# A change to a kernel

A Trainium2 kernel in raw Bass. Each change is traced through the code before it is run; then its result is given, and at the end why.

## The inputs

From the reference program:

~~~python
kernel_name = 'mk_metaformer_d4_conv_nhwc256_r4_afb31f'
~~~

The reference program's inputs, by name, type and shape:

~~~text
x: float32 [16, 16, 16, 64]
L0_conv_w1: float32 [64]
L0_conv_b1: float32 [1]
L0_conv_w2: float32 [64]
L0_conv_b2: float32 [1]
L0_conv_w3: float32 [64]
L0_conv_b3: float32 [1]
L0_ffn_attention_mask: float32 [8, 1, 1, 1024]
L0_ffn_wr: float32 [64, 1]
L0_ffn_br: float32 [1]
L0_ffn_w1: float32 [64, 256]
L0_ffn_b1: float32 [256]
L0_ffn_w2: float32 [256, 64]
L0_ffn_b2: float32 [64]
L1_conv_om_kernel: float32 [3, 3, 64, 27]
L1_conv_om_bias: float32 [27]
L1_conv_kernel: float32 [576, 64]
L1_conv_bias: float32 [64]
L1_ffn_gate_w: float32 [64, 8]
L1_ffn_gate_b: float32 [8]
L1_ffn_W1: float32 [8, 64, 128]
L1_ffn_b1: float32 [8, 128]
L1_ffn_W2: float32 [8, 128, 64]
L1_ffn_b2: float32 [8, 64]
L2_conv_W: float32 [64, 64]
L2_ffn_router_w: float32 [8, 64]
L2_ffn_w1: float32 [8, 64, 64]
L2_ffn_b1: float32 [8, 64]
L2_ffn_w2: float32 [8, 64, 64]
L2_ffn_b2: float32 [8, 64]
L3_conv_w: float32 [64, 64, 3, 3]
L3_conv_b: float32 [64]
L3_conv_u1: complex64 [64, 1, 1, 1]
L3_conv_u2: complex64 [1, 64, 1, 1]
L3_conv_u3: complex64 [1, 1, 3, 1]
L3_ffn_Wr: float32 [64, 8]
L3_ffn_br: float32 [8]
L3_ffn_ln_g: float32 [8, 64]
L3_ffn_ln_b: float32 [8, 64]
L3_ffn_W1: float32 [8, 64, 256]
L3_ffn_b1: float32 [8, 256]
L3_ffn_W2: float32 [8, 256, 64]
L3_ffn_b2: float32 [8, 64]
~~~

## The kernel

This version passes the check below. Parts that the changes do not touch are left out, as marked.

~~~python
from contextlib import ExitStack
import concourse.bass as bass
from concourse import mybir
F32 = mybir.dt.float32
F32R = mybir.dt.float32r
BF16 = mybir.dt.bfloat16
I32 = mybir.dt.int32
ALU = mybir.AluOpType
ACT = mybir.ActivationFunctionType
AX = mybir.AxisListType
P = 128
C = 64
IMG = 16
NT = 4
BLK = NT * P
PIX = IMG * IMG
E = 8
NB = 8
TAPS = 9
KEEP = PIX // 2 - 1
# ... lines 21 to 32 left out
def metaformer(nc, a, out):
    ctx = ExitStack()
    with ctx:
        def sb(name, shape, dt=F32):
            return ctx.enter_context(nc.sbuf_tensor(name, shape, dt))
        def sem(name):
            return ctx.enter_context(nc.semaphore(name))
        banks = ctx.enter_context(nc.psum_tensor("banks", [P, 8, 512], F32))
        bank = [banks[:, i, :] for i in range(8)]
        X = sb("X", [P, NB * NT, C])
        V = [sb(f"V{u}", [P, NT, C]) for u in range(2)]
        XN = sb("XN", [P, NT, C])
        VT = [sb(f"VT{u}", [C, BLK]) for u in range(2)]
# ... lines 46 to 57 left out
        yt = sb("yt", [P, PIX])
# ... lines 59 to 62 left out
        ident = sb("ident", [P, P])
        identb = sb("identb", [P, P], BF16)
        ones = sb("ones", [P, PIX])
# ... lines 66 to 68 left out
        before = sb("before", [P, 2, PIX])
# ... lines 70 to 87 left out
        Ex = view(scratch, 4 * BLK, (NT, PIX))
# ... lines 89 to 93 left out
        junk = sb("junk", [P, PIX])
# ... lines 95 to 103 left out
        tmp = sb("tmp", [P, NT, C])
# ... lines 105 to 121 left out
        S = view(scratch, 0, (3, 2, BLK))
# ... lines 123 to 131 left out
        b2 = {3: sb("b2_3", [E, C]), 5: sb("b2_5", [E, C]), 7: sb("b2_7", [E, C])}
        wgrow = sb("wgrow", [E, C])
        lng = sb("lng", [E, 2, C])
        lngT = sb("lngT", [P, 2, E])
        hid = view(scratch, 0, (4, BLK))
        lg = sb("lg", [P, NT, E])
        ex = sb("ex", [P, NT, E])
        mx = sb("mx", [P, NT])
        sc = sb("sc", [P, NT, E])
        oh1 = sb("oh1", [P, NT, E])
        oh2 = sb("oh2", [P, NT, E])
        l2 = sb("l2", [P, NT, E])
        zz = sb("zz", [P, NT])
        cw = [sb(f"cw{u}", [P, NT, E]) for u in range(2)]
# ... lines 146 to 152 stand in the diff
        sim = [view(region, 2 * BLK * (2 + u), (2, BLK)) for u in range(2)]
        tval = [sb(f"tval{u}", [P, NT, C]) for u in range(2)]
        Ko = sb("Ko", [C, C, TAPS])
        Ki = sb("Ki", [C, TAPS, C])
        Ki_hi = sb("Ki_hi", [P, TAPS, C], F32R)
        Ki_lo = sb("Ki_lo", [P, TAPS, C], F32R)
        c6b = sb("c6b", [P, C])
        ct = sb("ct", [C, BLK])
        ubc = sb("ubc", [P, 3, 2])
        va = sb("va", [C, 2])
        vb = sb("vb", [C, 2])
        vc = sb("vc", [P, 2, 3])
        dc = sb("dc", [P, 2, 2, 3])
# ... lines 166 to 196 left out
        v_turned = sem("v_turned")
        vt_ready = sem("vt_ready")
# ... lines 199 to 234 left out
        hat_made = sem("hat_made")
        hb_ready = sem("hb_ready")
        hb_done = sem("hb_done")
        z_psum = sem("z_psum")
        z_copied = sem("z_copied")
        ht_psum = sem("ht_psum")
        ht_ready = sem("ht_ready")
        xr_psum = sem("xr_psum")
        xr_ready = sem("xr_ready")
        yr_psum = sem("yr_psum")
        s_ready = sem("s_ready")
        s_used = sem("s_used")
        e_psum = sem("e_psum")
# ... lines 248 to 253 stand in the diff
        ch_act = sem("ch_act")
        sig_ready = sem("sig_ready")
        stored = sem("stored")
        x_v = a["x"].rearrange("b h w c -> (b h w) c").rearrange("(t p) c -> p t c", p=P)
        out_v = out.rearrange("b h w c -> (b h w) c").rearrange("(t p) c -> p t c", p=P)
        def row(ap):
            return ap.rearrange("(o n) -> o n", o=1)
        def col(ap):
            return ap.rearrange("(n o) -> n o", o=1)
        def bcast(ap, n):
            return row(ap).to_broadcast([n, ap.shape[0]])
        first_loads = [
            (gbias[:, 0:1], bcast(a["L0_conv_b1"], P)), (gbias[:, 1:2], bcast(a["L0_conv_b2"], P)),
            (gbias[:, 2:3], bcast(a["L0_conv_b3"], P)), (gbias[:, 3:4], bcast(a["L0_ffn_br"], P)),
            (Ko[:], a["L3_conv_w"].rearrange("o i h w -> o i (h w)")),
            (va[:], a["u1"]), (vb[:], a["u2"]),
            (ubc[:].rearrange("p h r -> p (h r)"), bcast(a["u3"].rearrange("h r -> (h r)"), P)),
        ]
        loads = [
            (W2b[:], a["L0_ffn_w2"].rearrange("(n p) c -> p n c", p=P)),
            (b1b[:], a["L0_ffn_b1"].rearrange("(n p) -> p n", p=P)), (b2b[:], row(a["L0_ffn_b2"])),
            (omb[:], col(a["L1_conv_om_bias"])),
# ... lines 276 to 282 stand in the diff
            (b2[5][:], a["L2_ffn_b2"]),
            (c6b[:], bcast(a["L3_conv_b"], P)),
            (Wg[7][:], a["L3_ffn_Wr"]), (bg[7][:], bcast(a["L3_ffn_br"], P)),
            (lng[:, 0, :], a["L3_ffn_ln_g"]), (lng[:, 1, :], a["L3_ffn_ln_b"]),
            (W2[7][:].rearrange("h (e j) c -> h e j c", j=2), a["L3_ffn_W2"].rearrange("e (j h) c -> h e j c", j=2)),
            (b1[7][:].rearrange("h (e j) -> h e j", j=2), a["L3_ffn_b1"].rearrange("e (j h) -> h e j", j=2)),
            (b2[7][:], a["L3_ffn_b2"]),
            (W2[5][0:C, :, 0:C], a["L2_ffn_w2"].rearrange("(n v) h c -> v h n c", v=2)[0]),
            (W2[5][C:P, :, C:2 * C], a["L2_ffn_w2"].rearrange("(n v) h c -> v h n c", v=2)[1]),
        ]
        for rows in (slice(0, C), slice(C, P)):
            first_loads += [
                (gcol[rows, 0:1], col(a["L0_conv_w1"])), (gcol[rows, 1:2], col(a["L0_conv_w2"])),
                (gcol[rows, 2:3], col(a["L0_conv_w3"])), (gcol[rows, 3:4], a["L0_ffn_wr"]),
            ]
            loads += [
# ... lines 299 to 304 stand in the diff
                (W1[5][rows].rearrange("c n (v h) -> c (n v) h", v=2), a["L2_ffn_w1"].rearrange("e c h -> c e h")),
                (W1[7][rows].rearrange("c (e j) h -> c e (j h)", j=2), a["L3_ffn_W1"].rearrange("e c h -> c e h")),
            ]
        def trips(eng, s, body):
            with eng.Fori(0, NB // 2 - 1) as i:
                body(i, s, s, 0)
            body(NB // 2 - 1, s, s + 1, NB)
        ctx.enter_context(nc.allow_non_contiguous_dma(reason="small vectors onto partitions"))
        block = ctx.enter_context(nc.Block())
        OFFS_PAIR = 0
        TAP_PAIR = (1, 1, 0, 0, 1, 1, 0, 0, 1)
        LAST_PAIR = (1, 0, 1, 0, 1, 0, 1, 0, 1)
        Z_PAIR = (1, 0, 1, 0)
        def pair(p):
# ... lines 319 to 322 left out
        def _(sp):
            for b in range(2):
                sp.dma_start(X[:, NT * b:NT * b + NT, :], x_v[:, NT * b:NT * b + NT, :]).then_inc(first_loaded, 16)
            for dst, src in first_loads:
                sp.dma_start(dst, src).then_inc(first_loaded, 16)
            for b in range(2, NB):
                sp.dma_start(X[:, NT * b:NT * b + NT, :], x_v[:, NT * b:NT * b + NT, :]).then_inc(x_loaded, 16)
# ... lines 330 to 332 left out
            with sp.Fori(0, NB) as b:
                sp.wait_ge(block_done, b + (7 * NB + 1 + CREDIT))
                sp.dma_start(out_v[:, bass.ds(b * NT, NT), :], X[:, bass.ds(b * NT, NT), :]).then_inc(stored, 16)
            sp.wait_ge(stored, 16 * NB)
        @block.gpsimd
        def _(pool):
            steps = [0]
            def link(ins):
                steps[0] += 1
                ins.then_inc(pool_step, 1)
                pool.wait_ge(pool_step, steps[0])
# ... lines 344 to 351 left out
            pool.memset(ident[:], 0.0)
            link(pool.memset(spread[:], 0.0))
            link(pool.affine_select(out=ident[:], in_=ident[:], compare_op=ALU.not_equal, fill=1.0, base=0,
                                    pattern=[[-1, P]], channel_multiplier=1))
            link(pool.tensor_copy(identb[:], ident[:]))
            pool.memset(before[:], 1.0).then_inc(consts_ready, 1)
            pool.wait_ge(consts_ready, 1)
            link(pool.affine_select(out=before[:], in_=before[:], compare_op=ALU.is_gt, fill=0.0, base=0,
                                    pattern=[[P, 2], [-1, PIX]], channel_multiplier=1))
# ... lines 361 to 385 left out
            def mul(out, x, y):
                link(pool.tensor_tensor(out, x, y, ALU.mult))
# ... lines 388 to 391 left out
            def over(v, n, axis):
                w = v.rearrange("p (o h w) -> p o h w", o=1, h=1) if axis == 0 else v.rearrange("p (o h w) -> p o h w", o=1, w=1)
                return w.to_broadcast([P, n, 3, 3])
            mhw = Mm[:].rearrange("p r (h w) -> p r h w", h=3)
            cp4 = cp[:].rearrange("p a r (h w) -> p a r h w", h=3)
            def products(v, axis):
                for r2 in range(2):
                    ins = pool.tensor_tensor(cp4[:, :, r2], mhw, over(v[:, r2], 2, axis), ALU.mult)
# ... lines 400 to 405 left out
            def front():
# ... lines 407 to 411 left out
                for r2 in range(2):
                    d2 = dc[:, 0].rearrange("p r (h w) -> p r h w", h=1).to_broadcast([P, 2, 3, 3])
                    ins = pool.tensor_tensor(cp4[:, r2], d2, over(dc[:, 1, r2], 2, 1), ALU.mult)
# ... lines 415 to 425 left out
            def times_q(t):
                for r2 in range(2):
                    ins = pool.tensor_tensor(cp[0:C, r2], t[:, r2:r2 + 1, :].to_broadcast([C, 2, TAPS]), qv[0:C], ALU.mult)
# ... lines 429 to 450 left out
            def inverse(j, norm, scale):
                if scale is None:
                    link(pool.tensor_scalar(factor(11), norm, 1e-12, None, ALU.add))
                else:
                    link(pool.tensor_scalar(factor(11), norm, scale, 1e-12, ALU.mult, ALU.add))
                link(pool.tensor_tensor(factor(j), factor(11), minus1[:], ALU.pow))
            def seg3(n):
# ... lines 458 to 471 left out
                pool.tensor_scalar(Mm[:].rearrange("p r k -> p (r k)"), msum[:, 0:2 * TAPS], factor(10), None, ALU.mult)
                pool.tensor_scalar(vc[:, 0], dc[:, 1, 0], factor(3), None, ALU.mult)
                pool.tensor_scalar(vc[:, 1], dc[:, 1, 1], factor(3), -1.0, ALU.mult, ALU.mult)
                link(pool.tensor_scalar(va[:], au[:], scl[0:C, 9:10], None, ALU.mult))
# ... lines 476 to 480 left out
            link(pool.tensor_scalar(vb[:, 1:2], vb[:, 1:2], -1.0, None, ALU.mult))
# ... lines 482 to 486 left out
            def sigma():
# ... lines 488 to 492 left out
                pool.tensor_tensor(invsig[:], factor(0), factor(1), ALU.mult).then_inc(sig_ready, 1)
            def prep(b, s):
# ... lines 495 to 505 left out
            def body(i, s, s_next, wrap):
                for u in range(2):
# ... lines 508 to 514 left out
                    if u == 0:
                        prep(i * 2 + 2 - wrap, s_next)
                    elif not wrap:
                        prep(i * 2 + 3, s)
# ... lines 519 to 530 left out
            prep(0, 0)
            for s in range(8):
                prep(1, s)
# ... lines 534 to 537 left out
                    powers(MOE0[s])
                if s == 6:
                    sigma()
                trips(pool, s, body)
        @block.scalar
        def _(act):
            def copy_turned(dst, ready):
                for h in range(2):
                    ins = act.activation(dst.rearrange("c (m h n) -> c m h n", m=2, h=2)[:, :, h, :],
                                         bank[6][h * C:(h + 1) * C, 0:2 * P].rearrange("c (m n) -> c m n", m=2), ACT.Copy)
                ins.then_inc(ready, 1)
            def pad(b, s, u):
                act.wait_ge(vt_ready, b + (NB * s + 1))
                act.activation(VP[u][:, :, 1:IMG + 1, 1:IMG + 1],
# ... lines 552 to 558 stand in the diff
                if s in SPLIT0:
                    copy_turned(VS[u][0:C], hi_ready)
                if s in PADDED and padded:
                    pad(b, s, u)
            def slot1(n):
                act.wait_ge(ch_pe, n * 3 + 3)
                act.activation(T1[:], bank[6][0:C, 256:256 + 2 * TAPS].rearrange("p (k r) -> p r k", r=2),
                               ACT.Copy).then_inc(ch_act, 1)
            def slot2(n):
                act.wait_ge(ch_pe, n * 3 + 4)
                v = bank[6][0:C, 256:256 + 2 * TAPS].rearrange("p (k r) -> p r k", r=2)
                act.activation(U[:, 0, :], v[:, 1, :], ACT.Copy, scale=-1.0)
                act.activation(U[:, 1:3, :], v, ACT.Copy).then_inc(ch_act, 1)
            def slot3(n):
                act.wait_ge(ch_pe, n * 3 + 5)
                act.activation(msum[:], bank[6][:, 280:280 + 2 * TAPS + 4], ACT.Copy).then_inc(ch_act, 1)
            def prep_ahead(i, u, s, s_next, wrap):
                if u == 0 and s_next < 8:
                    prep(i * 2 + 2 - wrap, s_next, 0)
                elif u == 1 and not wrap:
                    prep(i * 2 + 3, s, 1)
            def gate_stage(i, s, s_next, wrap):
                for u in range(2):
                    b = i * 2 + u
                    act.wait_ge(a_bias, b + 1)
                    for t in range(NT):
                        ins = act.activation(Ex[:, t, :], bank[2 * u][:, (t // 2) * PIX:(t // 2 + 1) * PIX], ACT.Exp,
# ... lines 586 to 593 left out
                    prep_ahead(i, u, s, s_next, wrap)
# ... lines 595 to 601 left out
            def topk_stage(i, s, s_next, wrap):
                for u in range(2):
# ... lines 604 to 608 left out
                    prep_ahead(i, u, s, s_next, wrap)
# ... lines 610 to 612 left out
            def hats_start(b):
                act.wait_ge(om_ready, b + 1)
                om = pair(OFFS_PAIR)[:, 1, 0:P].rearrange("p (t f) -> p t f", t=NT)
                act.activation(offs[:], om[:, :, 0:2 * TAPS], ACT.Copy)
# ... lines 617 to 623 left out
            def hats_part(g, v, q):
                act.wait_ge(hat_ready, g + (q + 1))
                act.activation(HB[v][:].rearrange("p n (a r) -> p a n r", a=2)[:, :, :, IMG * q:IMG * q + IMG],
                               (hats if q == 0 else rest)[:], ACT.Copy).then_inc(hb_ready, 1)
            def z_out(g, v, t):
                act.wait_ge(z_psum, g + 1)
                act.activation(Z[v][:, t, :].rearrange("p (h n) -> p h n", h=2),
                               pair(Z_PAIR[t])[:, :, 0:TAPS * C // 2], ACT.Copy).then_inc(z_copied, 1)
            def ht_out(g, slot, taps):
                act.wait_ge(ht_psum, g + 1)
                act.activation(HT[:, slot, 0:taps, :].rearrange("r k n -> r (k n)"),
                               bank[7][0:HAT, 0:taps * BLK // 2].bitcast(BF16), ACT.Copy).then_inc(ht_ready, 1)
            def xr_out(n, k):
                act.wait_ge(xr_psum, n + 1)
                act.wait_ge(s_ready, n + 1)
                act.activation(XR[:, k % 3, :], bank[0][:, :], ACT.Copy).then_inc(xr_ready, 1)
            def deform_start(s):
# ... lines 641 to 645 left out
                prep(1, s, 1)
# ... lines 647 to 655 left out
            def deform_stage(i, s, s_next, wrap):
                for u in range(2):
# ... lines 658 to 678 left out
                    if u == 0:
                        prep(i * 2 + 2 - wrap, s_next, 0, padded=False)
                    elif not wrap:
                        prep(i * 2 + 3, s, 1, padded=False)
# ... lines 683 to 703 left out
            def expert_stage(i, s, s_next, wrap):
                per = MOE[s]
                for u in range(2):
                    m = i * 2 + (MOE0[s] + u)
                    for c in range(per):
# ... lines 709 to 711 left out
                        if c == 1:
                            act.wait_ge(cw_turned, m + 1)
                            act.activation(cwT[:], bank[6][0:E, :], ACT.Copy).then_inc(cwt_ready, 1)
                        if s in STEP0 and u == 0 and c == per - 2:
                            slot2(i + STEP0[s])
                    prep_ahead(i, u, s, s_next, wrap)
            def similarities(m, u):
                for j in range(2):
                    act.wait_ge(e_psum, m + (j + 1))
                    act.activation(relu[u][:, j, :], bank[2 * u + j][:, :], ACT.Relu).then_inc(relu_ready, 1)
                act.wait_ge(relu_ready, m + 2)
                act.activation(sim[u].rearrange("p m n -> p (m n)"), relu[u].rearrange("p m n -> p (m n)"),
                               ACT.Square).then_inc(sim_ready, 1)
            def attention_stage(i, s, s_next, wrap):
# ... lines 726 to 731 stand in the diff
                    prep_ahead(i, u, s, s_next, wrap)
            act.preload_act_table(ACT.Exp)
            slot2(-1)
            act.wait_ge(ch_pe, 2)
            act.activation(msum[:, 0:2 * TAPS], bank[6][:, 280:280 + 2 * TAPS], ACT.Copy).then_inc(ch_act, 1)
            prep(0, 0, 0)
            prep(1, 0, 1)
            trips(act, 0, gate_stage)
            act.preload_act_table(ACT.Gelu_apprx_tanh)
            prep(1, 1, 1)
            trips(act, 1, topk_stage)
            act.preload_act_table(ACT.Exp)
            deform_start(2)
            trips(act, 2, deform_stage)
            act.preload_act_table(ACT.Gelu)
            for s, stage in enumerate((expert_stage, attention_stage, expert_stage, conv_stage, expert_stage), 3):
                prep(1, s, 1)
# ... lines 749 to 752 left out
        def _(pe):
# ... lines 754 to 758 left out
            for k in range(TAPS):
                ins = pe.transpose(bank[k // 8][0:C, (k % 8) * C:(k % 8 + 1) * C], Ko[:, :, k], ident[0:C, 0:C])
            ins.then_inc(set_pe, 1)
            def later_weights():
                pe.wait_ge(w_loaded, 16 * len(loads))
                pe.transpose(bank[2][0:C, 0:E], wgrow[:], ident[0:E, 0:E])
                for j in range(2):
                    ins = pe.transpose(bank[2][0:C, E * (j + 1):E * (j + 2)], lng[:, j, :], ident[0:E, 0:E])
# ... lines 767 to 777 left out
            def contract(vec):
                m = bank[6][:, 280:280 + 2 * TAPS]
                pe.matmul(m, vec[:, 0:1].to_broadcast([C, P]), U[:, 0:2, :].rearrange("p r k -> p (r k)"),
                          start=True, stop=False)
                pe.matmul(m, vec[:, 1:2].to_broadcast([C, P]), U[:, 1:3, :].rearrange("p r k -> p (r k)"),
# ... lines 783 to 803 left out
            def turn_v(b, s, u):
                if s or not isinstance(b, int) or b:
                    pe.wait_ge(vt_ready, b + NB * s)
# ... lines 807 to 809 left out
                for m in range(2):
                    ins = pe.transpose(bank[6][:, m * P:(m + 1) * P], V[u][:, 2 * m:2 * m + 2, :].rearrange("p t c -> p (t c)"),
                                       ident[:])
                ins.then_inc(v_turned, 1)
            def turn_xn(b, s, u):
                if s == 7:
                    pe.wait_ge(xn_ready, b + 1)
                    pe.wait_ge(vt_ready, b + (NB * s + 1))
                    for m in range(2):
                        ins = pe.transpose(bank[6][:, m * P:(m + 1) * P], XN[:, 2 * m:2 * m + 2, :].rearrange("p t c -> p (t c)"),
                                           ident[:])
                    ins.then_inc(xn_turned, 1)
            def prep(b, s, u):
                turn_v(b, s, u)
                turn_xn(b, s, u)
            def prep_ahead(part, i, u, s, s_next, wrap):
                if u == 0 and s_next < 8:
                    part(i * 2 + 2 - wrap, s_next, 0)
                elif u == 1 and not wrap:
                    part(i * 2 + 3, s, 1)
# ... lines 830 to 840 left out
            def gate_start(s):
                pe.wait_ge(vt_ready, 1)
                gate_rows(0, 0)
                prep(1, s, 1)
            def gate_stage(i, s, s_next, wrap):
                for u in range(2):
                    b = i * 2 + u
                    pe.wait_ge(vt_ready, b + 2)
# ... lines 849 to 855 left out
                    prep_ahead(prep, i, u, s, s_next, wrap)
            def topk_stage(i, s, s_next, wrap):
                for u in range(2):
                    b = i * 2 + u
                    pe.wait_ge(vt_ready, b + (NB * s + 1))
# ... lines 861 to 865 left out
                    pe.wait_ge(vt_ready, b + (NB * s + 2))
# ... lines 867 to 877 left out
                    prep_ahead(prep, i, u, s, s_next, wrap)
            def window(u, m, k):
                return VP[u][:, m, k // 3:k // 3 + IMG, k % 3:k % 3 + IMG]
            def offsets(v):
                om = pair(OFFS_PAIR)[0:3 * TAPS, 0, :]
                for k in range(TAPS):
                    pe.matmul(om, OMK_hi[:, k, :], window(v, slice(0, 2), k), start=(k == 0), stop=False)
                    ins = pe.matmul(om, OMK_lo[:, k, :], window(v, slice(0, 2), k), start=False, stop=(k == TAPS - 1))
                ins.then_inc(omt_psum, 1)
            def turn_offsets():
                for t in range(NT):
                    ins = pe.transpose(pair(OFFS_PAIR)[:, 1, 32 * t:32 * t + 3 * TAPS], omt[:, t * P:(t + 1) * P],
                                       ident[0:3 * TAPS, 0:3 * TAPS])
                ins.then_inc(om_ready, 1)
            def turn_output(dst):
                for h in range(2):
                    ins = pe.transpose(dst.rearrange("p (m h c) -> p h m c", m=2, h=2)[:, h], yt[:, h * P:(h + 1) * P], ident[:])
# ... lines 895 to 913 left out
            def gather(n, k, v):
                pe.wait_ge(s_ready, n + 1 + 3)
                for h in range(2):
                    for m in range(2):
                        ins = pe.matmul(bank[1][m * C:(m + 1) * C, 0:PIX], Z[v][:, 2 * m + h, k * C:(k + 1) * C],
                                        S[:, k % 3, h, m * PIX:(m + 1) * PIX], start=(k == 0 and h == 0),
                                        stop=(k == TAPS - 1 and h == 1), skip_group_check=True)
                ins.then_inc(s_used, 1)
            def deform_start(s):
# ... lines 923 to 929 left out
                prep(1, s, 1)
# ... lines 931 to 947 left out
            def deform_stage(i, s, s_next, wrap):
                for u in range(2):
# ... lines 950 to 1004 left out
                    if u == 0:
                        prep(i * 2 + 2 - wrap, s_next, 0)
                    elif not wrap:
                        prep(i * 2 + 3, s, 1)
# ... lines 1009 to 1015 left out
                    pe.wait_ge(vt_ready, b + (NB * s + 3) if more else NB * s + NB + 1)
# ... lines 1017 to 1044 left out
                    turn_output(bank[1][:, PIX:2 * PIX])
                    if not wrap:
                        turn_offsets()
            def logits(m, s, u):
                for t in range(NT):
                    v = VT[u][:, t * P:(t + 1) * P] if s == 7 else tokens(u, t)
                    ins = pe.matmul(bank[7][:, E * t:E * (t + 1)], v, Wg[s][:], start=True, stop=True)
                ins.then_inc(logits_ready, 1)
            def expert_start(s):
                logits(MOE0[s], s, 0)
                prep(1, s, 1)
            def expert_stage(i, s, s_next, wrap):
                per = MOE[s]
                for u in range(2):
# ... lines 1059 to 1061 left out
                    if more:
                        pe.wait_ge(vt_ready, b + (NB * s + 2))
# ... lines 1064 to 1072 left out
                    def second(c):
# ... lines 1074 to 1076 left out
                        for t in range(NT):
                            if c == 0:
                                pe.wait_ge(y_used, i * (2 * NT) + (NT * (MOE0[s] + u) + t + 1))
                            tok = slice(t * P, (t + 1) * P)
# ... lines 1081 to 1090 left out
                    for c in range(per):
                        if c + 1 < per:
                            first(c + 1)
                        if c == 0:
                            pe.wait_ge(cw_ready, m + 1)
                            pe.wait_ge(xt_ready if s == 7 else vt_ready, b + (2 if s == 7 else NB * s + 2) if more
# ... lines 1097 to 1101 left out
                            for t in range(NT):
                                ins = pe.transpose(bank[6][0:E, t * P:(t + 1) * P], cw[u][:, t, :], ident[:])
                            ins.then_inc(cw_turned, 1)
                        if c or s not in STEP0:
                            second(c)
                        if c == BIAS_AT[s]:
                            pe.wait_ge(cwt_ready, m + 1)
                            pe.wait_ge(lg_ready, m + (2 if more else 1))
                            for t in range(NT):
                                ins = pe.matmul(bank[7][:, 256 + t * C:256 + (t + 1) * C], cwT[:, t * P:(t + 1) * P], b2[s][:],
                                                start=True, stop=True)
                            ins.then_inc(b2_ready, 1)
                        if s in STEP0 and u == 0 and c == per - 3:
                            pe.wait_ge(cwt_ready, m + 1)
                            slot2(i + STEP0[s])
                        if s in STEP0 and u == 0 and c == per - 2:
                            pe.wait_ge(ch_act, i * 3 + (3 * STEP0[s] + 4))
                        if c == per - 2:
# ... lines 1120 to 1135 stand in the diff
            def attention_stage(i, s, s_next, wrap):
                for u in range(2):
                    b = i * 2 + u
                    if u == 0 or not wrap:
                        pe.wait_ge(vt_ready, b + (NB * s + 2))
                        pe.wait_ge(tval_ready, b + 1)
                        pe.wait_ge(relu_ready, i * 4 + (2 * u + 2))
                        attention_products(1 - u)
# ... lines 1144 to 1157 stand in the diff
                    pe.wait_ge(vp_ready, b + (NB + 1))
                    pe.wait_ge(block_done, b + (NB * s + 1))
                    for k in range(TAPS):
                        for j, kernel in enumerate((Ki_hi, Ki_lo)):
                            ins = pe.matmul(bank[4 + u][0:C, :], kernel[:, k, :], window(u, slice(0, 2), k),
                                            start=(k == 0 and j == 0), stop=(k == TAPS - 1 and j == 1))
                    ins.then_inc(y_ready, 1)
                    prep_ahead(prep, i, u, s, s_next, wrap)
                    pe.wait_ge(yt_ready, b + (NB + 1))
                    pe.matmul(bank[2 + u][:, PIX:PIX + 1], ones[0:C, 0:P], ones[0:C, 0:1], start=True, stop=True)
                    for t in range(NT):
                        ins = pe.transpose(bank[2 + u][:, t * C:(t + 1) * C], ct[:, t * P:(t + 1) * P], ident[0:C, 0:C])
                    ins.then_inc(y_turned, 1)
            prep(0, 0, 0)
            for s, stage in enumerate((gate_stage, topk_stage, deform_stage, expert_stage, attention_stage,
# ... lines 1173 to 1183 left out
                else:
                    if s == 1:
                        later_weights()
                    prep(1, s, 1)
                trips(pe, s, stage)
        @block.vector
        def _(vec):
# ... lines 1191 to 1196 left out
            def link(ins):
                mark(ins)
                settle()
# ... lines 1200 to 1211 left out
            for j, k in enumerate((0, 2, 3)):
                w = gcol[:, k:k + 1].to_broadcast([P, P])
# ... lines 1214 to 1226 left out
            def later_weights():
# ... lines 1228 to 1230 left out
                for rows in (slice(0, C), slice(C, P)):
                    mark(vec.tensor_copy(Ki_hi[rows], Ki[:]))
# ... lines 1233 to 1237 left out
                for rows in (slice(0, C), slice(C, P)):
                    mark(vec.tensor_tensor(Ki_lo[rows], Ki[:], Ki_hi[0:C].bitcast(F32), ALU.subtract))
# ... lines 1240 to 1242 left out
                for rows in (slice(0, C), slice(C, P)):
                    mark(vec.tensor_copy(Wg[5][rows], bank[2][0:C, 0:E]))
                    mark(vec.tensor_copy(lngT[rows], bank[2][0:C, E:3 * E].rearrange("c (j e) -> c j e", j=2)))
# ... lines 1246 to 1249 left out
                for e in range(E):
                    w = W1[7][:, 2 * e:2 * e + 2, :]
                    mark(vec.tensor_scalar(w, w, lngT[:, 0, e:e + 1], None, ALU.mult))
# ... lines 1253 to 1257 left out
            def stats_of(src, eps, ready):
                for t in range(NT):
                    mark(vec.bn_stats(stats[:, t, :], src(t)))
                settle()
                for t in range(NT):
                    mark(vec.bn_aggr(moments[:, t, :], stats[:, t, :]))
                settle()
                vec.tensor_scalar(vareps[:], moments[:, :, 1], eps, None, ALU.add).then_inc(ready, 1)
            def prep_stats(b, s):
                if s == 0 and not isinstance(b, int):
                    vec.wait_ge(x_loaded, 16 * (NB - 2))
                stats_of(lambda t: X[:, bass.ds(b * NT + t, 1), :].rearrange("p o c -> p (o c)"), EPS_OF[s], var_ready)
            def prep_norm(b, s, u):
# ... lines 1271 to 1277 stand in the diff
                    vec.wait_ge(v_ready, b + (NB * s + 1))
                    stats_of(lambda t: V[u][:, t, :], EPS_T, var2_ready)
                    vec.wait_ge(rstd2_ready, b + 1)
                    if not isinstance(b, int) or b:
                        vec.wait_ge(xn_turned, b)
                    for t in range(NT):
                        ins = vec.tensor_scalar(XN[:, t, :], V[u][:, t, :], moments[:, t, 0:1], rstd[:, t:t + 1],
                                                ALU.subtract, ALU.mult)
                    ins.then_inc(xn_ready, 1)
            def prep_split(b, s, u):
                if s in SPLIT0:
                    vec.wait_ge(hi_ready, b + (SPLIT0[s] + 1))
                    for h in range(2):
# ... lines 1291 to 1293 left out
                    ins.then_inc(xt_ready if s == 7 else vt_ready, 1)
# ... lines 1295 to 1305 left out
            def xblock(b):
                return X[:, bass.ds(b * NT, NT), :]
            def gate_stage(i, s, s_next, wrap):
                for u in range(2):
                    b = i * 2 + u
                    rows = bank[2 * u][:, :].rearrange("p (m n) -> p m n", m=2)
                    vec.wait_ge(a_rows, b + 1)
                    mark(vec.tensor_reduce(rowmax[:], rows, AX.X, ALU.max))
                    mark(vec.tensor_reduce(rowmin[:], rows, AX.X, ALU.min))
# ... lines 1315 to 1318 left out
                    mark(vec.tensor_scalar(xb1[:], x1[:], gbias[:, 0:1], None, ALU.mult))
                    settle()
                    for m in range(2):
                        mark(vec.tensor_scalar(phi[:, 2 * m:2 * m + 2], x1[:, 2 * m:2 * m + 2], hi1[:, m:m + 1], None, ALU.mult))
                        mark(vec.tensor_scalar(plo[:, 2 * m:2 * m + 2], x1[:, 2 * m:2 * m + 2], lo1[:, m:m + 1], None, ALU.mult))
# ... lines 1324 to 1328 left out
                    for t in range(NT):
                        m = t // 2
                        mark(vec.scalar_tensor_tensor(junk[:], bank[2 * u + 1][:, m * PIX:(m + 1) * PIX], gbias[:, 2:3],
                                                      Ex[:, t, :], ALU.add, ALU.mult, accum_out=num[:, t:t + 1]))
                        settle()
                    link(vec.reciprocal(den[:], den[:]))
                    vec.tensor_tensor(feats[:], num[:], den[:], ALU.mult).then_inc(a_feat, 1)
# ... lines 1336 to 1338 left out
                    for t in range(NT):
                        xt = X[:, bass.ds(b * NT + t, 1), :].rearrange("p o c -> p (o c)")
                        ins = vec.scalar_tensor_tensor(xt, V[u][:, t, :], gate[:, t:t + 1], xt, ALU.mult, ALU.add)
# ... lines 1342 to 1346 left out
            def topk_stage(i, s, s_next, wrap):
                for u in range(2):
# ... lines 1349 to 1351 left out
                    for t in range(NT):
                        mark(vec.scalar_tensor_tensor(Ex[:, t, 0:P], wrow[:, t * P:(t + 1) * P], 1.0, ident[:],
                                                      ALU.mult, ALU.mult, accum_out=wcol[:, t:t + 1]))
                    ahead(prep_stats, i, u, s, s_next, wrap)
                    settle()
                    for t in range(NT):
                        w = wrow[:, (t // 2) * PIX:(t // 2 + 1) * PIX]
                        mark(vec.scalar_tensor_tensor(Ex[:, t, :], w, wcol[:, t:t + 1], ones[:], ALU.is_gt, ALU.mult,
                                                      accum_out=above[:, t:t + 1]))
                    settle()
                    for t in range(NT):
                        w = wrow[:, (t // 2) * PIX:(t // 2 + 1) * PIX]
                        mark(vec.scalar_tensor_tensor(Ex[:, t, :], w, wcol[:, t:t + 1], before[:, t % 2, :], ALU.is_equal,
                                                      ALU.mult, accum_out=tied[:, t:t + 1]))
                    settle()
                    link(vec.tensor_tensor(above[:], above[:], tied[:], ALU.add))
                    mark(vec.scalar_tensor_tensor(coef[:], above[:], float(KEEP), wcol[:], ALU.is_lt, ALU.mult))
                    link(vec.tensor_tensor(XV[:], xblock(b), V[u][:], ALU.add))
# ... lines 1370 to 1372 left out
                    link(vec.tensor_tensor(tmp[:], bank[4 + u][:, 0:NT * C].rearrange("p (t c) -> p t c", t=NT),
                                           coef[:].rearrange("p (t o) -> p t o", o=1).to_broadcast([P, NT, C]), ALU.mult))
                    vec.tensor_tensor(xblock(b), XV[:], tmp[:], ALU.add).then_inc(block_done, 1)
# ... lines 1376 to 1378 left out
            def hats_distances(b):
                vec.wait_ge(emask_ready, b + 1)
                h5 = hats[:].rearrange("p a (m t k) g -> p a m t k g", m=2, t=2)
                for j in range(2):
                    for m in range(2):
                        off = offs[:, 2 * m:2 * m + 2, j:2 * TAPS:2].rearrange("p t (k o) -> p t k o", o=1)
                        mark(vec.tensor_tensor(h5[:, j, m], grid[:, j], off.to_broadcast([P, 2, TAPS, IMG]), ALU.add))
                settle()
                vec.nop().then_inc(dist_ready, 1)
                link(vec.tensor_scalar(mask[:], emask[:], 1.0, 0.5, ALU.add, ALU.mult))
                mark(vec.reciprocal(mask[:], mask[:]))
            def hats_masked(b):
                vec.wait_ge(hat_made, b + 1)
                settle()
                link(vec.tensor_tensor(hats[:, 0], hats[:, 0],
                                       mask[:].rearrange("p t (k o) -> p (t k) o", o=1).to_broadcast([P, NT * TAPS, IMG]),
                                       ALU.mult))
# ... lines 1396 to 1409 left out
            def products(n, k, p):
# ... lines 1411 to 1413 left out
                xr = XR[:, k % 3, :].rearrange("p (o n) -> p o n", o=1).to_broadcast([P, 2, BLK])
                vec.tensor_tensor(S[:, k % 3], pair(p), xr, ALU.mult).then_inc(s_ready, 1)
# ... lines 1416 to 1425 left out
            def deform_stage(i, s, s_next, wrap):
                for u in range(2):
# ... lines 1428 to 1458 left out
                    vec.tensor_scalar(yt[:], bank[1][:, 0:PIX], kcb[:], None, ALU.add).then_inc(yt_ready, 1)
                    vec.wait_ge(y_turned, b + 1)
                    vec.tensor_tensor(xblock(b), xblock(b), bank[1][:, PIX:2 * PIX].rearrange("p (t c) -> p t c", t=NT),
# ... lines 1462 to 1464 left out
            def wide(ap):
                return ap.rearrange("p (t o) -> p t o", o=1).to_broadcast([P, NT, E])
            def choose(m, s):
                vec.wait_ge(logits_ready, m + 1)
                raw = bank[7][:, 0:NT * E].rearrange("p (t e) -> p t e", t=NT)
                if s != 5:
                    link(vec.tensor_tensor(sc[:], raw, bg[s][:].rearrange("p (o e) -> p o e", o=1).to_broadcast([P, NT, E]),
                                           ALU.add))
                    raw = sc[:]
                link(vec.tensor_reduce(mx[:], raw, AX.X, ALU.max))
                link(vec.tensor_tensor(lg[:], raw, wide(mx[:]), ALU.subtract))
                vec.nop().then_inc(lg_ready, 1)
                link(vec.scalar_tensor_tensor(sc[:], lg[:], 0.0, prio[:], ALU.is_equal, ALU.mult))
                link(vec.tensor_reduce(mx[:], sc[:], AX.X, ALU.max))
                link(vec.tensor_tensor(oh1[:], sc[:], wide(mx[:]), ALU.is_equal))
                link(vec.scalar_tensor_tensor(l2[:], oh1[:], -1e30, lg[:], ALU.mult, ALU.add))
                link(vec.tensor_reduce(mx[:], l2[:], AX.X, ALU.max))
                link(vec.tensor_tensor(oh2[:], l2[:], wide(mx[:]), ALU.is_equal))
                link(vec.tensor_tensor(sc[:], oh2[:], prio[:], ALU.mult))
                link(vec.tensor_reduce(mx[:], sc[:], AX.X, ALU.max))
                link(vec.tensor_tensor(oh2[:], sc[:], wide(mx[:]), ALU.is_equal))
                link(vec.tensor_tensor(oh1[:], oh1[:], oh2[:], ALU.add))
            def weigh(m, s, u):
                vec.wait_ge(ex_ready, m + 1)
                link(vec.tensor_reduce(zz[:], ex[:], AX.X, ALU.add))
                mark(vec.tensor_tensor(oh1[:], oh1[:], ex[:], ALU.mult))
                link(vec.reciprocal(zz[:], zz[:]))
                link(vec.tensor_tensor(cw[u][:], oh1[:], wide(zz[:]), ALU.mult))
                if s != 3:
                    link(vec.tensor_reduce(zz[:], cw[u][:], AX.X, ALU.add))
                    link(vec.tensor_scalar(zz[:], zz[:], 1e-12, None, ALU.max))
                    link(vec.reciprocal(zz[:], zz[:]))
                    link(vec.tensor_tensor(cw[u][:], cw[u][:], wide(zz[:]), ALU.mult))
# ... lines 1498 to 1505 left out
            def expert_stage(i, s, s_next, wrap):
                per = MOE[s]
                for u in range(2):
# ... lines 1509 to 1514 left out
                    if s == 5:
                        link(vec.tensor_tensor(XV[:], xblock(b), V[u][:], ALU.add))
# ... lines 1517 to 1525 left out
                    for t in range(NT):
                        mark(vec.tensor_tensor(prod[:, t], bank[2 + t][:, :].rearrange("p (e c) -> p e c", e=E),
                                               cw[u][:, t, :].rearrange("p (e o) -> p e o", o=1).to_broadcast([P, E, C]), ALU.mult))
                        settle()
                        vec.sem_inc(y_used, 1)
                    for t in range(NT):
                        mark(vec.tensor_reduce(summed[:, t, :], prod[:, t].rearrange("p e c -> p c e"), AX.X, ALU.add))
                    settle()
                    vec.tensor_tensor(xblock(b), XV[:], summed[:], ALU.add).then_inc(block_done, 1)
                    rewind()
                    vec.wait_ge(block_done, b + (NB * s + 1 + CREDIT))
            def attention_values(b, u):
                link(vec.tensor_tensor(tmp[:], V[u][:], V[u][:], ALU.mult))
                link(vec.tensor_reduce(ssq[:], tmp[:], AX.X, ALU.add))
# ... lines 1540 to 1547 stand in the diff
                for u in range(2):
                    b = i * 2 + u
                    ahead(prep_stats, i, u, s, s_next, wrap)
                    if u == 0 or not wrap:
# ... lines 1552 to 1558 stand in the diff
                    vec.wait_ge(block_done, b + (NB * s + 1 + CREDIT))
            def conv_stage(i, s, s_next, wrap):
                for u in range(2):
                    b = i * 2 + u
                    ahead(prep_stats, i, u, s, s_next, wrap)
                    link(vec.tensor_tensor(tmp[:], xblock(b), c6b[:].rearrange("p (o c) -> p o c", o=1).to_broadcast([P, NT, C]),
                                           ALU.add))
                    ahead(prep_norm, i, u, s, s_next, wrap)
                    ahead(prep_split, i, u, s, s_next, wrap)
                    vec.wait_ge(y_ready, b + (NB + 1))
                    vec.tensor_copy(ct[:], bank[4 + u][0:C, :]).then_inc(yt_ready, 1)
                    vec.wait_ge(sig_ready, 1)
                    vec.wait_ge(y_turned, b + (NB + 1))
                    vec.scalar_tensor_tensor(xblock(b), bank[2 + u][:, 0:PIX].rearrange("p (t c) -> p t c", t=NT),
                                             invsig[:, 0:1], tmp[:], ALU.mult, ALU.add).then_inc(block_done, 1)
                    rewind()
                    vec.wait_ge(block_done, b + (NB * s + 1 + CREDIT))
            prep_stats(0, 0)
            prep_norm(0, 0, 0)
            prep_split(0, 0, 0)
            rewind()
            for s, stage in enumerate((gate_stage, topk_stage, deform_stage, expert_stage, attention_stage,
                                       expert_stage, conv_stage, expert_stage)):
                if s == 2:
                    deform_start(s)
                elif s in MOE:
                    expert_start(s)
                else:
# ... lines 1587 to 1596 stand in the diff
_UNUSED = ("L0_ffn_attention_mask",)
def kernel(**inputs):
    import numpy as _np
    import concourse.bacc as _bacc
    from concourse import mybir as _mybir
    from concourse.bass_utils import run_bass_kernel_spmd as _run
    nc = _bacc.Bacc("TRN2", target_bir_lowering=False, num_devices=1)
    arrays, args = {}, {}
    for name, value in inputs.items():
        if name in _UNUSED:
            continue
        v = _np.ascontiguousarray(value)
        if name in _SPLIT:
            name = _SPLIT[name]
# ... lines 1611 to 1617 left out
~~~

## The check

Each version is built for the chip and then run in the instruction-level simulator with its race detector on. The run must end, and the outputs must be finite and agree with the reference within bounds. A version can fail by a data race, a semaphore race, a deadlock, NaN or inf, wrong values, a read of memory that it has not written, or a refusal by the build. The simulator fills memory that was never written with NaN and refuses most reads of bytes that still belong to an earlier tile.

## Change 1, to the kernel above

~~~diff
--- before.py
+++ after.py
@@ -146,7 +146,9 @@
         cwT = sb("cwT", [E, BLK])
         prod = view(scratch, 4 * BLK, (NT, E, C))
         summed = sb("summed", [P, NT, C])
-        We = sb("We", [C, C])
+        We = sb("We", [P, C])
+        VM = [sb(f"VM{u}", [P, PIX]) for u in range(2)]
+        ya = sb("ya", [P, PIX])
         ssq = sb("ssq", [P, NT])
         inv2 = [sb(f"inv2{u}", [P, NT]) for u in range(2)]
         relu = [view(region, 2 * BLK * u, (2, BLK)) for u in range(2)]
@@ -248,6 +250,8 @@
         t_psum = sem("t_psum")
         relu_ready = sem("relu_ready")
         sim_ready = sem("sim_ready")
+        ya_psum = sem("ya_psum")
+        ya_ready = sem("ya_ready")
         tval_ready = sem("tval_ready")
         ch_req = sem("ch_req")
         ch_pe = sem("ch_pe")
@@ -276,7 +280,6 @@
             (bg[3][:], bcast(a["L1_ffn_gate_b"], P)),
             (W2[3][:], a["L1_ffn_W2"].rearrange("e h c -> h e c")),
             (b1[3][:], a["L1_ffn_b1"].rearrange("e h -> h e")), (b2[3][:], a["L1_ffn_b2"]),
-            (We[:], a["L2_conv_W"]),
             (wgrow[:], a["L2_ffn_router_w"]),
             (b1[5][0:C], a["L2_ffn_b1"].rearrange("(n v) h -> v h n", v=2)[0]),
             (b1[5][C:P], a["L2_ffn_b1"].rearrange("(n v) h -> v h n", v=2)[1]),
@@ -299,6 +302,7 @@
                 (OMK[rows], a["L1_conv_om_kernel"].rearrange("h w c f -> c (h w) f")),
                 (KC[rows], a["L1_conv_kernel"].rearrange("(k c) f -> c k f", c=C)),
                 (kcb[rows], col(a["L1_conv_bias"])),
+                (We[rows], a["L2_conv_W"]),
                 (Wg[3][rows], a["L1_ffn_gate_w"]),
                 (W1[1][rows], a["L0_ffn_w1"].rearrange("c (n p) -> c n p", p=P)),
                 (W1[3][rows], a["L1_ffn_W1"].rearrange("e c h -> c e h")),
@@ -552,7 +556,9 @@
                                VS[u][:].rearrange("c (m y x) -> c m y x", m=2, y=IMG), ACT.Copy).then_inc(vp_ready, 1)
             def prep(b, s, u, padded=True):
                 act.wait_ge(v_turned, b + (NB * s + 1 + CREDIT))
-                if s in (4, 7):
+                if s == 4:
+                    act.activation(VM[u][:], bank[6][:, 0:PIX], ACT.Copy).then_inc(vt_ready, 1)
+                if s == 7:
                     copy_turned(VT[u][:], vt_ready)
                 if s == 7:
                     act.wait_ge(xn_turned, b + 1)
@@ -726,6 +732,8 @@
                 for u in range(2):
                     if u == 0 or not wrap:
                         similarities(i * 4 + 2 * (u + 1), 1 - u)
+                    act.wait_ge(ya_psum, i * 2 + (u + 1))
+                    act.activation(ya[:], bank[4 + u][:, 0:PIX], ACT.Copy).then_inc(ya_ready, 1)
                     prep_ahead(i, u, s, s_next, wrap)
             def conv_stage(i, s, s_next, wrap):
                 for u in range(2):
@@ -1120,16 +1128,18 @@
                             prep_ahead(turn_v, i, u, s, s_next, wrap)
                     prep_ahead(turn_xn, i, u, s, s_next, wrap)
             def attention_products(u):
-                for t in range(NT):
-                    ins = pe.matmul(bank[7][:, 256 + t * C:256 + (t + 1) * C], VT[u][:, t * P:(t + 1) * P], We[:],
-                                    start=True, stop=True)
+                image = [slice(m * C, (m + 1) * C) for m in range(2)]
+                for h in range(2):
+                    for m in range(2):
+                        ins = pe.matmul(bank[2 * u + m][:, h * PIX:(h + 1) * PIX], VM[u][image[m], h * P:(h + 1) * P],
+                                        VM[u][image[m], :], start=True, stop=True)
+                        if h:
+                            ins.then_inc(e_psum, 1)
+                for h in range(2):
+                    for m in range(2):
+                        ins = pe.matmul(bank[7 if m == 0 else 6][:, 256 + h * C:256 + (h + 1) * C],
+                                        VM[u][image[m], h * P:(h + 1) * P], We[image[m], :], start=True, stop=True)
                 ins.then_inc(t_psum, 1)
-                for t in range(NT):
-                    m = t // 2
-                    ins = pe.matmul(bank[2 * u + m][:, (t % 2) * PIX:(t % 2 + 1) * PIX], VT[u][:, t * P:(t + 1) * P],
-                                    VT[u][:, m * PIX:(m + 1) * PIX], start=True, stop=True)
-                    if t % 2:
-                        ins.then_inc(e_psum, 1)
             def attention_start(s):
                 attention_products(0)
                 prep(1, s, 1)
@@ -1144,14 +1154,17 @@
                     pe.wait_ge(block_done, b + (NB * s + 1))
                     pe.wait_ge(sim_ready, b + 1)
                     pe.wait_ge(tval_ready, b + 1)
-                    for t in range(NT):
-                        m = t // 2
-                        for j in range(2):
-                            o = j * PIX + (t % 2) * P
-                            ins = pe.matmul(bank[4 + u][:, t * C:(t + 1) * C], sim[u][:, m, o:o + P], tval[u][:, 2 * m + j, :],
-                                            start=(j == 0), stop=(j == 1))
+                    for j in range(2):
+                        for m in range(2):
+                            ins = pe.matmul(bank[4 + u][m * C:(m + 1) * C, 0:PIX], tval[u][:, 2 * m + j, :],
+                                            sim[u][:, m, j * PIX:(j + 1) * PIX], start=(j == 0), stop=(j == 1),
+                                            skip_group_check=True)
+                    ins.then_inc(ya_psum, 1)
+                    prep_ahead(prep, i, u, s, s_next, wrap)
+                    pe.wait_ge(ya_ready, b + 1)
+                    for h in range(2):
+                        ins = pe.transpose(bank[4 + u][:, PIX + h * P:PIX + (h + 1) * P], ya[:, h * P:(h + 1) * P], ident[:])
                     ins.then_inc(y_ready, 1)
-                    prep_ahead(prep, i, u, s, s_next, wrap)
             def conv_stage(i, s, s_next, wrap):
                 for u in range(2):
                     b = i * 2 + u
@@ -1271,7 +1284,8 @@
                 vec.wait_ge(rstd_ready, b + (NB * s + 1))
                 vec.wait_ge(v_turned, b + (NB * s + 1))
                 for t in range(NT):
-                    ins = vec.tensor_scalar(V[u][:, t, :], X[:, bass.ds(b * NT + t, 1), :].rearrange("p o c -> p (o c)"),
+                    place = 2 * (t % 2) + t // 2 if s == 4 else t
+                    ins = vec.tensor_scalar(V[u][:, place, :], X[:, bass.ds(b * NT + t, 1), :].rearrange("p o c -> p (o c)"),
                                             moments[:, t, 0:1], rstd[:, t:t + 1], ALU.subtract, ALU.mult)
                 ins.then_inc(v_ready, 1)
                 if s == 7:
@@ -1540,8 +1554,11 @@
                 link(vec.tensor_scalar(ssq[:], ssq[:], 1e-12, None, ALU.max))
                 link(vec.reciprocal(inv2[u][:], ssq[:]))
                 vec.wait_ge(t_psum, b + 1)
-                vec.tensor_tensor(tval[u][:], bank[7][:, 256:512].rearrange("p (t c) -> p t c", t=NT), scale_of(u),
-                                  ALU.mult).then_inc(tval_ready, 1)
+                for m in range(2):
+                    inv = inv2[u][:].rearrange("p (h m o) -> p h m o", m=2, o=1)[:, :, m].to_broadcast([P, 2, C])
+                    ins = vec.tensor_tensor(tval[u][:, 2 * m:2 * m + 2, :],
+                                            bank[7 if m == 0 else 6][:, 256:256 + P].rearrange("p (t c) -> p t c", t=2), inv, ALU.mult)
+                ins.then_inc(tval_ready, 1)
             def scale_of(u):
                 return inv2[u][:].rearrange("p (t o) -> p t o", o=1).to_broadcast([P, NT, C])
             def attention_stage(i, s, s_next, wrap):
@@ -1552,7 +1569,9 @@
                         attention_values(b + 1, 1 - u)
                     ahead(prep_norm, i, u, s, s_next, wrap)
                     vec.wait_ge(y_ready, b + 1)
-                    link(vec.tensor_tensor(tmp[:], bank[4 + u][:, 0:256].rearrange("p (t c) -> p t c", t=NT), scale_of(u), ALU.mult))
+                    turned = bank[4 + u][:, PIX:2 * PIX].rearrange("p (h m c) -> p h m c", h=2, m=2)
+                    link(vec.tensor_tensor(tmp[:].rearrange("p (m h) c -> p h m c", m=2), turned,
+                                           inv2[u][:].rearrange("p (h m o) -> p h m o", m=2, o=1).to_broadcast([P, 2, 2, C]), ALU.mult))
                     vec.tensor_tensor(xblock(b), xblock(b), tmp[:], ALU.add).then_inc(block_done, 1)
                     ahead(prep_split, i, u, s, s_next, wrap)
                     rewind()
@@ -1587,10 +1606,10 @@
                     if s == 1:
                         later_weights()
                     prep_stats(1, s)
+                    if s == 4:
+                        attention_values(0, 0)
                     prep_norm(1, s, 1)
                     prep_split(1, s, 1)
-                    if s == 4:
-                        attention_values(0, 0)
                     rewind()
                 trips(vec, s, stage)
 _SPLIT = {"L3_conv_u1": "u1", "L3_conv_u2": "u2", "L3_conv_u3": "u3"}
~~~

### Trace

1. The hunks, in order.
- Allocation: `We` grows from 64 to 128 partitions. `VM[0..1]` and `ya`, each [128, 256] fp32, are new, adding 3 KiB per partition.
- Semaphores: `ya_psum` and `ya_ready` are new.
- Loads: `We` is loaded once per half, so `loads` gains one entry.
- ACT `prep`: at s=4 it copies `bank[6][:, 0:256]` to `VM[u]` in one instruction.
- ACT stage: copies `bank[4+u][:, 0:256]` to `ya`.
- PE `attention_products`: E products go to banks 2u and 2u+1, then values go to banks 7 and 6, columns 256:384.
- PE stage: y is built channel-major, then `prep_ahead`, then two transposes into columns 256:512.
- DVE `prep_norm`: token slots are permuted at s=4.
- DVE values: two products from banks 7 and 6.
- DVE output: reads columns 256:512 in (h m c) order.
- DVE start: `attention_values(0, 0)` moves ahead of `prep_norm(1, 4, 1)`.

2. Space and load. The total cannot be formed, since many allocations are left out; growth is 3072 bytes. The Bass notes reserve a short tile's bytes on all partitions, so `We` costs nothing more. Both halves of `We` are written by entries of `loads`, and PE waits `16 * len(loads)` in `later_weights` at s=1, before s=4. The count follows the list.

3. Does the permutation give the layout that the matmuls need? `place = 2*(t%2)+t//2` sends t=0,1,2,3 to 0,2,1,3. `turn_v` transposes slots 0:2 (t0, t2) into columns 0:128 and slots 2:4 (t1, t3) into 128:256. Rows 0:64 hold image 0 and rows 64:128 hold image 1; columns are pixels 0..255. `VM[u][image[m], h*P:(h+1)*P]` is therefore half h of image m. Both operands start at partition 0 or 64 with K=64, and `We[image[m], :]` starts at the same partition. Shapes are [128, 256] and [128, 64], within one bank.

4. Scales. `ssq` and `inv2` follow slots, index 2h+m. For m=1, `[:, :, m]` of `(h m o)` picks 1 and 3, which are t2 and t3. They multiply columns 256+64h and land in `tval[2m+h]`. The y matmul takes `tval[u][:, 2*m+j, :]` with `sim[u][:, m, j*PIX:(j+1)*PIX]`, key half j against 256 queries. The result is [channel, query], summed over both halves. The transpose of half h gives [pixel, (m c)]; `turned` is (h m c) and the `tmp` view sends it to slot 2m+h = t. `inv2` is read as (h m). The values agree with the old formula.

5. Do row tiles share a bank? The two images are row tiles. E uses bank 2u for m=0 and 2u+1 for m=1. Values use 7 for m=0 and 6 for m=1. The PSUM page of the Trainium skill says different row tiles may not write one bank and quadrant together; here they never do. The `e_psum` increments come on h=1, first m=0, then m=1, the order in which `similarities` waits for banks 2u and 2u+1. The one `t_psum` increment sits on the last value matmul; the Trainium skill's TensorE page says matmuls complete in program order, so bank 7 is complete too.

6. Accumulation in bank 4+u. Order is j0m0 (start, partitions 0:64), j0m1 (start, 64:128), j1m0, j1m1. `first_mm` clears only the quadrants written, per the skill's PSUM page, so the second start leaves image 0's bits. The transposes later clear bits in the bank, but the sums are finished and copied by then (`pe.wait_ge(ya_ready, b + 1)`).

7. Bank 6 is the new shared bank. Could DVE read columns 256:384 while PE turns the next V into columns 0:256? At start: PE runs `attention_products(0)`, then `prep(1, 4, 1)`. The turn needs block 1's V, produced by `prep_norm(1, 4, 1)`, which now follows `attention_values(0, 0)`. The `v_ready` wait of `turn_v` is in lines left out, though V cannot be read correctly without it. With it, DVE's bank 6 read precedes the turn.

8. Trip i=0, u=0: PE waits `vt_ready >= 34`, so ACT's copy of bank 6 for block 1 is done before value products write bank 6. It also waits `tval_ready >= 1`, so DVE's read of block 0's values is done. DVE runs `attention_values(1, 1)`, then `prep_norm(2)`; PE's turn of block 2 follows. ACT reads bank 6 only after `v_turned`, hence after DVE. At i=1, u=1 (b=3) the waits are 37 and 4, the same chain. At i=3, u=0 (b=6), products are for block 7, and the turn of block 0 at s=5 needs `prep_norm(0, 5, 0)`, after `attention_values(7, 1)`. At u=1 neither happens. The conv chain's slots in bank 6 appear only in expert stages in printed lines; ACT's slot reads in earlier stages precede its s=4 copies in its queue.

9. Does the moved `attention_values(0, 0)` read V[0] without an ordering? `prep_norm(1)` waited `v_turned`, and that cover now comes later. V[0] was written in the last s=3 trip at u=0. PE turned it in that half, then produced block 7's results, which DVE awaited before finishing s=3. That supplies the order. `prep_stats(1, s)` also settles steps in between. `moments` and `rstd` survive, since `attention_values` touches only `tmp`, `ssq`, `inv2` and `tval`.

10. Is there a cycle? Start: DVE waits `t_psum >= 1`; PE's products for block 0 need the copy of block 0, made by ACT in s=3's wrap. Then DVE normalises block 1, PE turns, ACT copies. The exact waits before `attention_start` are left out. Stage b=0: PE products, y matmuls, `ya_psum` to 1, then turn of block 2. DVE's `prep_norm(2)` comes before its `y_ready` wait and needs `v_turned` for block 1 only. ACT finishes `similarities(2, 1)`, waits `ya_psum >= 1`, copies, then waits for the turn. PE meets `ya_ready >= 1`, transposes, raises `y_ready`. No circle appears. At b=7, `ya_psum` reaches 8 and `ya_ready` 8, with no prep. `y_ready` still adds one per block, so conv's `b + (NB + 1)` remains right.

11. Reuse of buffers. `ya` for b+1 is written after `ya_psum >= b+2`, raised by a matmul issued after the previous transposes. `VM[u]` for b+2 is written after its turn, which follows PE's products on block b. `tval[1-u]` is rewritten after DVE has met the preceding `y_ready`, now raised later than the y matmuls. Bank 4+u is rewritten after the `block_done` wait, which covers DVE's read of two blocks earlier.

12. Operands. ACT and DVE write SBUF from PSUM as fp32; each DVE instruction has one PSUM input. The output AP has three free dimensions. `vt_ready` still gets one increment per block, since `copy_turned` also incremented only its last instruction.

13. Weighing: no fault was followed to an end. The riskiest new access is DVE's read of bank 6 columns 256:384 beside PE's turning and ACT's copying there. It is closed by running `attention_values` before `prep_norm` and by `pe.wait_ge(vt_ready, b + (NB * s + 2))`. What remains is the unseen space total and the unseen waits around the start. The forecast is a pass.

Verdict before the run: it passes the check (chance of passing: 85 in 100).

### Result

The version passed the check. It also gave the right result on a Trainium2 chip.

## Why change 1 passed

A near version failed with a data race:

~~~text
PsumBankConflict: PSUM bank conflict (core 0): DVE READ(banks) and the earlier Activation READ(banks) both use PSUM bank 6, partitions 0-31, and nothing orders them: the earlier instruction is Activation instruction #469 and engine DVE is only synchronized with Activation instructions through #468.
Prior Instruction I-2418 : ACT Activation wait:S[v_turned]>=36 out=[dt.float32@VM1_set:[[256, 128], [1, 256]]] in=[dt.float32@banks_set+3072:[[4096, 128], [1, 256]], 0, 1, 0] func=ActivationFunctionType.Copy  update:S[vt_ready]++1
[cut]
~~~

From that version to this one:

~~~diff
--- before.py
+++ after.py
@@ -1607,8 +1607,8 @@
                         later_weights()
                     prep_stats(1, s)
+                    if s == 4:
+                        attention_values(0, 0)
                     prep_norm(1, s, 1)
                     prep_split(1, s, 1)
-                    if s == 4:
-                        attention_values(0, 0)
                     rewind()
                 trips(vec, s, stage)
~~~

In the passing version, bank 6 serves two uses during attention. ACT copies turned V from it with `act.activation(VM[u][:], bank[6][:, 0:PIX], ACT.Copy)`, and DVE reads the second image's values with `bank[7 if m == 0 else 6][:, 256:256 + P]`. The columns differ, but the PSUM page says any two engines in one bank and quadrant collide, two reads included.

At the start, the order comes from `attention_values(0, 0)` standing before `prep_norm(1, s, 1)`. DVE ends its bank 6 read before it writes block 1's V. PE can turn that V, and ACT can copy it, only afterwards. The `v_ready` wait on PE is left out, so that link is inferred.

The near version calls `attention_values(0, 0)` last. Block 1's V is then ready before DVE reads the values. The message names the pair: a DVE read of bank 6 against the `VM1_set` copy waiting `v_turned>=36`, with DVE synchronized with Activation only through #468 while the copy is #469. That copy is likely block 1's.

Inside the trips, `attention_values(b + 1, 1 - u)` already precedes `ahead(prep_norm, ...)`. In the other direction, PE waits `pe.wait_ge(vt_ready, b + (NB * s + 2))` before its products write bank 6.

The trace in hindsight. The forecast was right. Step 7 decided it by the real cause: the values are read before `prep_norm(1, 4, 1)`. It rested on a left-out `v_ready` wait and named PE's turn, while the near run caught ACT's copy after it.

Step 8, "only in expert stages in printed lines", is false: `slot2(-1)` and the `msum` copy read bank 6 at ACT's startup.

Step 10, "needs `v_turned` for block 1 only", is likely false. If the message's 36 is block 1's wait, 34 + CREDIT, then CREDIT is 2. `prep_norm(2)` waits 35, which is 33 real turns, through block 0. By the same count step 9's "that cover" is likely false too: `prep_norm(1, 4, 1)` waits 34, which is 32 real turns and ends with s=3, so it never covered block 0's V.

Step 9's ordering through s=3 and step 10's start rested on left-out lines. The pass settles the space total and the absence of a deadlock in the runs made.

To carry over. When a change gives a PSUM bank a second use, check at the stage start and in each trip that one engine's read is ordered before the other engine's access to that bank and quadrant, even where both only read and the columns differ.
